# A change to a kernel

A Trainium2 kernel in Tile. Each change is traced through the code before it is run; then its result is given, and at the end why.

## The kernel

This version passes the check below. Parts that the changes do not touch are left out, as marked.

~~~python
import math
from contextlib import ExitStack
import numpy as np
import concourse.bass as bass
import concourse.tile as tile
from concourse import mybir
F32 = mybir.dt.float32
AF = mybir.ActivationFunctionType
ALU = mybir.AluOpType
AX = mybir.AxisListType
PSUM = bass.MemoryType.PSUM
B = 2
C = 512
CC = 4
HW = 1024
NP = 8
# ... lines 17 to 22 left out
    return np.concatenate([v, v], axis=0)
def _column(v):
    out = np.zeros((128, 1), np.float32)
    v = np.asarray(v).reshape(-1)
    if v.size == 1:
        out[:] = v
    else:
        out[: v.size, 0] = v
    return out
def _pack(parts):
    at, n = {}, 0
    for name, a in parts:
        at[name] = (n, a.shape[1])
        n += a.shape[1]
    return np.ascontiguousarray(np.concatenate([a for _, a in parts], axis=1)), at
# ... lines 38 to 43 left out
def constants():
    p = np.arange(128)
    px, py = (p % 32).astype(np.float32), (p // 32).astype(np.float32)
    neg_y = np.stack([-(py + 4.0 * c) for c in range(8)], axis=1).astype(np.float32)
    j = np.arange(64)
    gx, gy = (j % 8).astype(np.float32), (j // 8).astype(np.float32)
    gj = np.zeros((128, 64), np.float32)
    gj[0:16], gj[16:32] = gx, gy
    line = (2.0 * np.arange(32, dtype=np.float32) / np.float32(31) - 1.0).astype(np.float32)
# ... lines 53 to 58 stand in the diff
        ("minus", np.broadcast_to(np.array([0.0, -1.0], np.float32), (128, 2))),
        ("neg_xh", -px[:, None] - np.float32(0.5)),
        ("neg_yh", neg_y - np.float32(0.5)),
        ("gx", np.broadcast_to(gx, (128, 64))),
        ("gy", np.broadcast_to(gy, (128, 64))),
        ("gj", gj),
# ... lines 65 to 75 stand in the diff
    z = np.zeros
    parts = []
    for name in ("bn1_g", "bn1_b", "bn2_g", "bn2_b", "out_b", "mlp_b1", "mlp_b2"):
        parts.append((name, _per_partition(i["L0_conv_" + name])))
    parts.append(("odw", _twice(np.asarray(i["L0_conv_off_dw_w"]).reshape(64, 36))))
    parts.append(("odw_b", _twice(np.asarray(i["L0_conv_off_dw_b"]).reshape(64, 1))))
    for name in ("cpb_b1", "cpb_b3"):
        parts.append((name, _column(i["L0_conv_" + name])))
    for name in ("cpb_b2", "cpb_w3"):
        halves = np.asarray(i["L0_conv_" + name]).reshape(2, 64, 1)
        parts.append((name, np.concatenate([_twice(halves[0]), _twice(halves[1])], axis=1)))
    parts.append(("cpb_w1", np.asarray(i["L0_conv_cpb_w1"]).T))
    for name in ("dw_b", "pw_b", "dc_b", "ln_g", "ln_b", "a_dw_b", "a_pw_b"):
        parts.append((name, _per_partition(i["L1_conv_" + name])))
# ... lines 90 to 96 stand in the diff
        parts.append((name, _per_partition(i["L3_conv_" + name])))
    b_qkv = np.asarray(i["L3_conv_b_qkv"]).reshape(8, 3, 64)
    parts.append(("b_q", _per_partition(b_qkv[:, 0].reshape(-1))))
    parts.append(("b_k", _per_partition(b_qkv[:, 1].reshape(-1))))
    vec, vec_at = _pack(parts)
    cst, cst_at, taps = constants()
    off_pw = np.asarray(i["L0_conv_off_pw_w"])
# ... lines 104 to 110 left out
        for a in range(2):
            pw_all[64 * h : 64 * h + 64, 2 * h + a, :] = off_pw[a][:, None]
    vw = np.asarray(i["L0_conv_vw"])
    vw_stack = z((128, CC, 64), f)
# ... lines 115 to 121 stand in the diff
        "vec": vec,
        "cst": cst,
        "taps": taps,
        "qw": _pair_blocks(np.asarray(i["L0_conv_qw"])),
        "kw": _pair_blocks(np.asarray(i["L0_conv_kw"])),
# ... lines 127 to 147 left out
class Net:
    def __init__(self, ctx, tc, ins, vec_at, cst_at):
        self.tc, self.nc, self.ins = tc, tc.nc, ins
        self.vec_at, self.cst_at = vec_at, cst_at
        self.keep = ctx.enter_context(tc.tile_pool(name="keep", bufs=1))
        self.x = self.keep.tile([128, B, CC, HW], F32, name="x_all", tag="x_all")
        self.vec_t = self.load("vec", self.keep)
        self.cst_t = self.load("cst", self.keep)
    def load_x(self):
        for b in range(B):
            for cc in range(CC):
                queue = (self.nc.sync, self.nc.gpsimd)[cc % 2]
                rows = slice(128 * cc, 128 * cc + 128)
                queue.dma_start(out=self.x[:, b, cc, :], in_=self.ins["x"][b, rows, :])
    def load(self, name, pool):
        src = self.ins[name]
        t = pool.tile(list(src.shape), F32, name=name + "_t", tag=name)
        self.nc.sync.dma_start(out=t, in_=src)
        return t
# ... lines 167 to 171 left out
    def vec(self, name, i=0, rows=slice(None)):
        at = self.vec_at[name][0] + i
        return self.vec_t[rows, at : at + 1]
    def vecs(self, name):
        at, n = self.vec_at[name]
        return self.vec_t[:, at : at + n]
# ... lines 178 to 219 stand in the diff
    xnT = simT.rearrange("p (b q) (h c) -> p b (q h) c", b=B, c=C)
    with ExitStack() as ctx:
        w = net.pool(ctx, "qkv_w")
        ps = net.psum(ctx, "qkv_ps", 8)
        qw, kw, vw = (net.load(n, w) for n in ("qw", "kw", "vw"))
        pw_feat, pw_all = net.load("pw_feat", w), net.load("pw_all", w)
# ... lines 226 to 229 left out
        def bank(name):
            return ps.tile([128, 512], F32, name=name, tag="ps")
        with ExitStack() as part:
# ... lines 233 to 238 left out
            for p in range(NP):
                b, cc = divmod(p, CC)
                xn = tmp.tile([128, HW], F32, name="xn", tag="xn")
# ... lines 242 to 253 left out
                for q in range(2):
                    pt = bank("pt")
# ... lines 256 to 292 left out
                wts = tmp.tile([128, 8, 512], F32, name="wts", tag="wts", bufs=1)
                hx = tmp.tile([128, 512], F32, name="hx", tag="hx")
                t = tmp.tile([128, 512], F32, name="ht", tag="ht")
                hat(nc, hx, t, grid[0], net.cst("neg_xh"))
                for c in range(8):
                    t = tmp.tile([128, 512], F32, name="ht", tag="ht")
# ... lines 299 to 363 left out
            pos = tmp.tile([32, 64, 32], F32, name="pos", tag="pos")
# ... lines 365 to 377 left out
def biased_scores(net, q_pad, kbd, feat, w2, simT):
    nc = net.nc
    with ExitStack() as ctx:
        ctx.enter_context(net.tc.manual_schedule(engines={mybir.EngineType.PE}))
        small = net.pool(ctx, "cpb_w", 1)
        first = net.pool(ctx, "cpb_ab", 4)
# ... lines 384 to 386 left out
        ps_h = net.psum(ctx, "cpb_ps_h", 3)
# ... lines 388 to 403 left out
        parts = {}
# ... lines 405 to 439 left out
                ph = ps_h.tile([128, HW], F32, name="ph", tag="ph")
# ... lines 441 to 451 left out
            lo = lows.tile([128, HW], F32, name="lo", tag="lo")
            nc.scalar.activation(lo, phs[0], AF.Relu, bias=b2_lo)
            hi = highs.tile([128, HW], F32, name="hi", tag="hi")
# ... lines 455 to 457 left out
        def last_layer(sim, j, sums, n):
            for t in range(2):
                nc.tensor.matmul(
# ... lines 461 to 465 left out
                    skip_group_check=True,
                )
        def scores(p):
            sim = ps_sim.tile([128, HW], F32, name="sim", tag="sim")
            for n in range(2):
                for t in range(2):
                    nc.tensor.matmul(
# ... lines 473 to 477 left out
                        skip_group_check=True,
# ... lines 479 to 486 left out
        for p, j in groups:
# ... lines 488 to 492 left out
            for t in range(2):
                pair = [hidden(2 * p + t, j + k, t == 1 and k == 1) for k in range(2)]
                sums.append(second_layer(pair))
                if pending is not None:
                    last_layer(sim, pending[1], pending[2], t)
            if j == 0:
                if pending is not None:
                    store(pending[0], sim)
                sim = scores(p)
            pending = (p, j, sums)
# ... lines 503 to 653 stand in the diff
                    )
                else:
# ... lines 656 to 726 stand in the diff
            nc.vector.tensor_reduce(pooled[:, cc, 0:1], src, AX.X, ALU.max)
            nc.vector.tensor_reduce(pooled[:, cc, 1:2], src, AX.X, ALU.add)
            nc.vector.tensor_scalar(
                pooled[:, cc, 1:2], pooled[:, cc, 1:2], 1.0 / HW, None, ALU.mult
            )
            nc.vector.tensor_scalar(
# ... lines 733 to 735 left out
                net.vec("a_dw_b", cc),
                ALU.mult,
                ALU.add,
            )
        pg = bank("pg")
        for oc in range(CC):
# ... lines 742 to 748 stand in the diff
                )
        gs = tmp.tile([128, CC, 2], F32, name="gs", tag="gs")
        nc.vector.tensor_tensor(
            gs,
            pg[:, : 2 * CC].rearrange("p (c t) -> p c t", t=2),
# ... lines 754 to 780 stand in the diff
        nc.vector.tensor_copy(whole, inside)
        nc.vector.tensor_copy(first, whole)
        nc.vector.tensor_tensor(above, first, inside, ALU.is_gt)
# ... lines 784 to 790 stand in the diff
        nc.vector.tensor_tensor(away, at, first, ALU.subtract)
        near = []
        for k in range(2):
            t = new(f"near{k}")
            nc.scalar.activation(t, away, AF.Abs, bias=net.cst("minus")[:, k : k + 1])
            nc.scalar.activation(t, t, AF.Relu, bias=1.0, scale=-1.0)
            near.append(t)
        for k in range(4):
            dy, dx = divmod(k, 2)
# ... lines 800 to 899 stand in the diff
    nc.vector.tensor_scalar(pos, pos, 0.0, 10.0, ALU.max, ALU.mult)
    nc.vector.tensor_tensor(out, pos, tmp, ALU.add)
def layer2(net):
    nc, x = net.nc, net.x
    with ExitStack() as ctx:
        w = net.pool(ctx, "l2_w")
        tmp = net.pool(ctx, "l2_tmp", 2)
        ps = net.psum(ctx, "l2_ps", 6)
# ... lines 908 to 910 left out
        ones = w.tile([128, 128], F32, name="ones2", tag="ones2")
        nc.gpsimd.memset(ones, 1.0)
        def bank(name):
            return ps.tile([128, 512], F32, name=name, tag="ps")
# ... lines 915 to 976 left out
                norm = tmp.tile([128, 512], F32, name="norm", tag="norm")
# ... lines 978 to 989 left out
def layer3(net, out):
    nc, x = net.nc, net.x
    ident = net.cst("ident")
    scale = 64**-0.5
    with ExitStack() as ctx:
        w = net.pool(ctx, "l3_w")
        act = net.pool(ctx, "l3_act", 1)
        tmp = net.pool(ctx, "l3_tmp", 2)
        ps = net.psum(ctx, "l3_ps", 2)
        def banks(name):
            return ps.tile([128, HW], F32, name=name, tag="two")
# ... lines 1001 to 1011 left out
        mean = w.tile([128, B, CC], F32, name="mean", tag="mean")
# ... lines 1013 to 1040 left out
        add = w.tile([128, B, CC], F32, name="add", tag="add")
# ... lines 1042 to 1045 left out
        for b in range(B):
# ... lines 1047 to 1117 left out
            with net.tc.manual_schedule(engines={mybir.EngineType.PE}):
                ahead = probabilities(0, 0)
                for at_step, (hp, n, i) in enumerate(steps):
# ... lines 1121 to 1131 left out
                            pt = ps.tile([128, 512], F32, name="pt", tag="pt")
# ... lines 1133 to 1145 left out
                    po = ps.tile([128, 512], F32, name="po", tag="po")
                    for t in range(8):
                        for r, aT in zip((0, 64), aTs):
                            c0 = 128 * hp + r
                            nc.tensor.matmul(
# ... lines 1151 to 1155 left out
                                skip_group_check=True,
                            )
                    nc.vector.tensor_copy(o[:, hp, half(n)], po)
            for oc in range(CC):
# ... lines 1160 to 1169 left out
                y = tmp.tile([128, HW], F32, name="y", tag="y")
                nc.vector.scalar_tensor_tensor(
                    y, pf, net.vec("b_out", oc), x[:, b, oc, :], ALU.add, ALU.add
                )
                nc.sync.dma_start(out=out[b, 128 * oc : 128 * oc + 128, :], in_=y)
def program(tc, ins, out, vec_at, cst_at):
# ... lines 1176 to 1183 stand in the diff
    import concourse.bacc as _bacc
    from concourse.bass_utils import run_bass_kernel_spmd as _run
    arrays, vec_at, cst_at = layouts(inputs)
    nc = _bacc.Bacc("TRN2", target_bir_lowering=False, num_devices=1)
    ins = {
# ... lines 1189 to 1196 left out
~~~

## The check

Each version is built for the chip and then run in the instruction-level simulator with its race detector on. The run must end, and the outputs must be finite and agree with the reference within bounds. A version can fail by a data race, a semaphore race, a deadlock, NaN or inf, wrong values, a read of memory that it has not written, or a refusal by the build. The simulator fills memory that was never written with NaN and refuses most reads of bytes that still belong to an earlier tile. Tile gives a tile its slot at its first write; tiles of one tag take their slots in the order in which the code first writes them, while other ready work may be reordered; a deadlock over slots is found when the kernel is built.

## Change 1, to the kernel above

~~~diff
--- before.py
+++ after.py
@@ -53,6 +53,12 @@
     groups = np.zeros((128, 128), np.float32)
     for g in range(8):
         groups[16 * g : 16 * g + 16, 16 * g : 16 * g + 16] = 1.0 / 16
+    y, x = np.divmod(np.arange(HW), 32)
+    taps = np.zeros((HW, 9, 2), np.float32)
+    for k in range(9):
+        taps[:, k, 0] = y + k // 3 - 1
+        taps[:, k, 1] = x + k % 3 - 1
+    taps = taps.reshape(8, 128, 18).transpose(1, 0, 2).reshape(128, 144)
     parts = [
         ("ident", np.eye(128, dtype=np.float32)),
         ("groups", groups),
@@ -65,11 +71,6 @@
         ("line", np.broadcast_to(line, (128, 32))),
     ]
     packed, at = _pack(parts)
-    y, x = np.divmod(np.arange(HW), 32)
-    taps = np.zeros((18, HW), np.float32)
-    for k in range(9):
-        taps[2 * k] = y + k // 3 - 1
-        taps[2 * k + 1] = x + k % 3 - 1
     return packed, at, taps
 def layouts(i):
     f = np.float32
@@ -90,7 +91,10 @@
     dw = np.asarray(i["L1_conv_dw_w"]).reshape(2, 128, 9)
     parts.append(("dw", np.concatenate([dw[0], dw[1]], axis=1)))
     parts.append(("a_dw", _per_partition(np.asarray(i["L1_conv_a_dw_w"])[:, 0, 1, 1])))
-    parts.append(("off_b", _column(i["L1_conv_off_b"])))
+    off_b = np.zeros((128, 1), np.float32)
+    for r in (0, 32):
+        off_b[r : r + 18, 0] = np.asarray(i["L1_conv_off_b"])
+    parts.append(("off_b", off_b))
     parts.append(("bq", _column(i["L2_conv_bq"])))
     parts.append(("gamma", _column(i["L2_conv_gamma"])))
     for name in ("gn_scale", "gn_bias", "b_out"):
@@ -115,7 +119,7 @@
     for g in range(8):
         vw_stack[64 * (g % 2) : 64 * (g % 2) + 64, g // 2] = vw[g].T
     off_w = np.asarray(i["L1_conv_off_w"]).reshape(18, CC, 128, 9).transpose(2, 1, 3, 0)
-    dc_w = np.asarray(i["L1_conv_dc_w"]).reshape(C, CC, 128, 9).transpose(2, 1, 3, 0)
+    dc_w = np.asarray(i["L1_conv_dc_w"]).reshape(C, CC, 128, 9).transpose(2, 3, 1, 0)
     qkv = np.asarray(i["L3_conv_W_qkv"]).reshape(C, 8, 3, 64)
     arrays = {
         "x": np.asarray(i["x"]).reshape(B, C, HW),
@@ -178,42 +182,67 @@
     def cst(self, name, rows=slice(None)):
         at, n = self.cst_at[name]
         return self.cst_t[rows, at : at + n]
-    def pool(self, ctx, name, bufs=1):
-        return ctx.enter_context(self.tc.tile_pool(name=name, bufs=bufs))
-    def psum(self, ctx, name, bufs=1):
-        return ctx.enter_context(self.tc.tile_pool(name=name, bufs=bufs, space=PSUM))
+    def pool(self, ctx, name, bufs=1, **kw):
+        return ctx.enter_context(self.tc.tile_pool(name=name, bufs=bufs, **kw))
+    def psum(self, ctx, name, bufs=1, **kw):
+        return ctx.enter_context(self.tc.tile_pool(name=name, bufs=bufs, space=PSUM, **kw))
 def half(n):
     return slice(512 * n, 512 * n + 512)
+def weave(main, aside, first=0, every=1):
+    for i, _ in enumerate(main):
+        if i >= first and (i - first) % every == 0:
+            next(aside, None)
+    for _ in aside:
+        pass
 def hat(nc, out, tmp, src, neg_at):
     nc.scalar.activation(tmp, src, AF.Abs, bias=neg_at)
     nc.scalar.activation(out, tmp, AF.Relu, bias=1.0, scale=-1.0)
-def layer0(net):
-    nc, x = net.nc, net.x
+def layers0and1(net):
+    nc = net.nc
     bn = 1.0 / math.sqrt(1.0 + 1e-5)
-    with ExitStack() as l0:
-        sim_pool = net.pool(l0, "l0_sim")
+    s2 = net.keep.tile([128, CC], F32, name="s2", tag="s2")
+    nc.vector.tensor_scalar(s2, net.vecs("bn2_g"), bn, None, ALU.mult)
+    with ExitStack() as later:
+        scores = ExitStack()
+        sim_pool = net.pool(scores, "l0_sim", side="right")
         simT = sim_pool.tile([128, NP, HW], F32, name="simT", tag="simT")
         vbd = sim_pool.tile([128, NP, 128], F32, name="vbd", tag="vbd")
         out_w = net.load("out_w", sim_pool)
-        s2 = sim_pool.tile([128, CC], F32, name="s2", tag="s2")
-        nc.vector.tensor_scalar(s2, net.vecs("bn2_g"), bn, None, ALU.mult)
         with ExitStack() as l0a:
             big = net.pool(l0a, "l0_q")
             q_pad = big.tile([128, NP, 34, 34], F32, name="q_pad", tag="q_pad")
             kbd = big.tile([128, NP, 128], F32, name="kbd", tag="kbd")
-            dram = l0a.enter_context(
-                net.tc.tile_pool(name="cpb_dram", bufs=1, space=bass.MemoryType.DRAM)
-            )
+            dram = net.pool(l0a, "cpb_dram", space=bass.MemoryType.DRAM)
             feat = dram.tile([32, 2048], F32, name="feat_d", tag="feat_d")
             w2 = net.load("w2", big)
             queries_keys_values(net, bn, simT, q_pad, kbd, vbd, feat)
             biased_scores(net, q_pad, kbd, feat, w2, simT)
+        later.enter_context(net.tc.manual_schedule(engines={mybir.EngineType.PE}))
         with ExitStack() as l0b:
-            wts = net.pool(l0b, "l0_mlp_w")
-            mlp_w1 = net.load("mlp_w1", wts)
-            mlp_w2 = net.load("mlp_w2", wts)
-            softmax_values(net, simT, vbd, out_w)
-            mlp(net, s2, mlp_w1, mlp_w2)
+            mlp = Mlp(net, l0b, s2)
+            soft = net.pool(scores, "att_tmp", 2, side="right")
+            with ExitStack() as ctx:
+                ps = net.psum(ctx, "att_ps", 4)
+                for _ in softmax_values(net, 0, simT, vbd, soft, ps):
+                    pass
+            mlp.open_psum(l0b)
+            with ExitStack() as ctx:
+                ps = net.psum(ctx, "att_ps1", 1)
+                project(net, 0, simT, out_w, mlp.bank)
+                weave(mlp.run(0), softmax_values(net, 1, simT, vbd, soft, ps), 1, 3)
+                project(net, 1, simT, out_w, mlp.bank)
+            scores.close()
+            features = Features(net, later)
+            with ExitStack() as ctx:
+                ps = net.psum(ctx, "ft_ps0", 2)
+                weave(mlp.run(1), features.run(0, ps), 4, 1)
+        with ExitStack() as l1:
+            deform = Deform(net, l1, features)
+            with ExitStack() as ctx:
+                ps = net.psum(ctx, "ft_ps1", 1)
+                weave(deform.run(0), features.run(1, ps), 10, 2)
+            for _ in deform.run(1):
+                pass
 def queries_keys_values(net, bn, simT, q_pad, kbd, vbd, feat):
     nc, x = net.nc, net.x
     ident = net.cst("ident")
@@ -503,151 +532,172 @@
         for n in range(2):
             last_layer(sim, pending[1], pending[2], n)
         store(NP - 1, sim)
-def softmax_values(net, simT, vbd, out_w):
+def softmax_values(net, b, simT, vbd, tmp, ps):
+    nc = net.nc
+    ident = net.cst("ident")
+    def banks(name):
+        return ps.tile([128, HW], F32, name=name, tag="two")
+    def attention(p):
+        pt = banks("pt").rearrange("p (h j) -> p h j", j=64)
+        for c in range(8):
+            nc.tensor.transpose(
+                pt[:, 2 * c : 2 * c + 2, :].rearrange("p h j -> p (h j)"),
+                simT[:, p, 128 * c : 128 * c + 128],
+                ident,
+            )
+        m = tmp.tile([128, 16], F32, name="m", tag="m")
+        nc.vector.tensor_reduce(m, pt, AX.X, ALU.max)
+        e = tmp.tile([128, 16, 64], F32, name="e", tag="e")
+        nc.vector.tensor_tensor(e, pt, m.unsqueeze(2).to_broadcast([128, 16, 64]), ALU.subtract)
+        nc.scalar.activation(e, e, AF.Exp)
+        s = tmp.tile([128, 16], F32, name="s", tag="s")
+        nc.vector.tensor_reduce(s, e, AX.X, ALU.add)
+        nc.vector.reciprocal(s, s)
+        nc.vector.tensor_tensor(e, e, s.unsqueeze(2).to_broadcast([128, 16, 64]), ALU.mult)
+        return e
+    def values(p, e):
+        pb = banks("pb")
+        for c in range(8):
+            nc.tensor.transpose(
+                pb[:, 128 * c : 128 * c + 128],
+                e[:, 2 * c : 2 * c + 2, :].rearrange("p h j -> p (h j)"),
+                ident,
+            )
+        at = tmp.tile([128, HW], F32, name="at", tag="at")
+        nc.scalar.copy(at, pb)
+        return at
+    def product(p, at):
+        po = banks("po")
+        for n in range(2):
+            nc.tensor.matmul(
+                po[:, half(n)], lhsT=vbd[:, p, :], rhs=at[:, half(n)], start=True, stop=True
+            )
+        nc.vector.tensor_copy(simT[:, p, :], po)
+    first = CC * b
+    ahead = attention(first)
+    yield
+    for p in range(first, first + CC):
+        now = ahead
+        if p + 1 < first + CC:
+            ahead = attention(p + 1)
+            yield
+        at = values(p, now)
+        yield
+        product(p, at)
+        yield
+def project(net, b, simT, out_w, bank):
     nc, x = net.nc, net.x
-    ident = net.cst("ident")
-    with ExitStack() as ctx:
-        tmp = net.pool(ctx, "att_tmp", 2)
-        ps_t = net.psum(ctx, "att_ps_t", 2)
-        ps_o = net.psum(ctx, "att_ps_o", 4)
-        for p in range(NP):
-            b, cc = divmod(p, CC)
-            pt = ps_t.tile([128, 16, 64], F32, name="pt", tag="pt")
-            for c in range(8):
-                nc.tensor.transpose(
-                    pt[:, 2 * c : 2 * c + 2, :].rearrange("p h j -> p (h j)"),
-                    simT[:, p, 128 * c : 128 * c + 128],
-                    ident,
-                )
-            m = tmp.tile([128, 16], F32, name="m", tag="m")
-            nc.vector.tensor_reduce(m, pt, AX.X, ALU.max)
-            e = tmp.tile([128, 16, 64], F32, name="e", tag="e")
-            nc.vector.tensor_tensor(e, pt, m.unsqueeze(2).to_broadcast([128, 16, 64]), ALU.subtract)
-            nc.scalar.activation(e, e, AF.Exp)
-            s = tmp.tile([128, 16], F32, name="s", tag="s")
-            nc.vector.tensor_reduce(s, e, AX.X, ALU.add)
-            nc.vector.reciprocal(s, s)
-            nc.vector.tensor_tensor(e, e, s.unsqueeze(2).to_broadcast([128, 16, 64]), ALU.mult)
-            pb = ps_t.tile([128, HW], F32, name="pb", tag="pt")
-            for c in range(8):
-                nc.tensor.transpose(
-                    pb[:, 128 * c : 128 * c + 128],
-                    e[:, 2 * c : 2 * c + 2, :].rearrange("p h j -> p (h j)"),
-                    ident,
-                )
-            at = tmp.tile([128, HW], F32, name="at", tag="at")
-            nc.scalar.copy(at, pb)
-            for n in range(2):
-                po = ps_o.tile([128, 512], F32, name="po", tag="po")
-                nc.tensor.matmul(po, lhsT=vbd[:, p, :], rhs=at[:, half(n)], start=True, stop=True)
-                nc.vector.tensor_copy(simT[:, p, half(n)], po)
-            if cc == CC - 1:
-                for oc in range(CC):
-                    for n in range(2):
-                        po = ps_o.tile([128, 512], F32, name="po", tag="po")
-                        for k in range(CC):
-                            nc.tensor.matmul(
-                                po,
-                                lhsT=out_w[:, k, 128 * oc : 128 * oc + 128],
-                                rhs=simT[:, CC * b + k, half(n)],
-                                start=(k == 0),
-                                stop=(k == CC - 1),
-                            )
-                        xt = x[:, b, oc, half(n)]
-                        nc.vector.scalar_tensor_tensor(
-                            xt, po, net.vec("out_b", oc), xt, ALU.add, ALU.add
-                        )
-def mlp(net, s2, mlp_w1, mlp_w2):
-    nc, x = net.nc, net.x
-    with ExitStack() as ctx:
-        xp = net.pool(ctx, "mlp_x", 2)
-        hp = net.pool(ctx, "mlp_h", 20)
-        ps_h = net.psum(ctx, "mlp_ps_h", 4)
-        ps_o = net.psum(ctx, "mlp_ps_o", 4)
-        for t in range(4):
-            b, n = divmod(t, 2)
-            xn = xp.tile([128, CC, 512], F32, name="xn2", tag="xn2")
+    for oc in range(CC):
+        for n in range(2):
+            po = bank("po")
+            for k in range(CC):
+                nc.tensor.matmul(
+                    po,
+                    lhsT=out_w[:, k, 128 * oc : 128 * oc + 128],
+                    rhs=simT[:, CC * b + k, half(n)],
+                    start=(k == 0),
+                    stop=(k == CC - 1),
+                )
+            xt = x[:, b, oc, half(n)]
+            nc.vector.scalar_tensor_tensor(xt, po, net.vec("out_b", oc), xt, ALU.add, ALU.add)
+class Mlp:
+    LAG = 2
+    def __init__(self, net, ctx, s2):
+        self.net, self.s2 = net, s2
+        w = net.pool(ctx, "mlp_w")
+        self.xp = net.pool(ctx, "mlp_x", 2)
+        self.hp = net.pool(ctx, "mlp_h", self.LAG + 3)
+        self.w1, self.w2 = net.load("mlp_w1", w), net.load("mlp_w2", w)
+    def open_psum(self, ctx):
+        self.acc = self.net.psum(ctx, "mlp_acc", 1)
+        self.ps = self.net.psum(ctx, "mlp_ps", 2)
+    def bank(self, name):
+        return self.ps.tile([128, 512], F32, name=name, tag="ps")
+    def run(self, b):
+        net, nc, x = self.net, self.net.nc, self.net.x
+        for n in range(2):
+            xn = self.xp.tile([128, CC, 512], F32, name="xn2", tag="xn2")
             for cc in range(CC):
                 nc.vector.tensor_scalar(
                     xn[:, cc, :],
                     x[:, b, cc, half(n)],
-                    s2[:, cc : cc + 1],
+                    self.s2[:, cc : cc + 1],
                     net.vec("bn2_b", cc),
                     ALU.mult,
                     ALU.add,
                 )
+            accs = [
+                self.acc.tile([128, 512], F32, name="acc", tag=f"acc{oc}") for oc in range(CC)
+            ]
             hs = []
+            def add(m):
+                for oc in range(CC):
+                    nc.tensor.matmul(
+                        accs[oc],
+                        lhsT=self.w2[:, m, 128 * oc : 128 * oc + 128],
+                        rhs=hs[m],
+                        start=(m == 0),
+                        stop=(m == 15),
+                    )
             for m in range(16):
-                ph = ps_h.tile([128, 512], F32, name="ph", tag="ph")
+                ph = self.bank("ph")
                 for k in range(CC):
                     nc.tensor.matmul(
                         ph,
-                        lhsT=mlp_w1[:, k, 128 * m : 128 * m + 128],
+                        lhsT=self.w1[:, k, 128 * m : 128 * m + 128],
                         rhs=xn[:, k, :],
                         start=(k == 0),
                         stop=(k == CC - 1),
                     )
-                h = hp.tile([128, 512], F32, name="h", tag="h")
+                h = self.hp.tile([128, 512], F32, name="h", tag="h")
                 nc.scalar.activation(h, ph, AF.Gelu, bias=net.vec("mlp_b1", m))
                 hs.append(h)
+                if m >= self.LAG:
+                    add(m - self.LAG)
+                yield
+            for m in range(16 - self.LAG, 16):
+                add(m)
             for oc in range(CC):
-                po = ps_o.tile([128, 512], F32, name="po", tag="po")
-                for m in range(16):
-                    nc.tensor.matmul(
-                        po,
-                        lhsT=mlp_w2[:, m, 128 * oc : 128 * oc + 128],
-                        rhs=hs[m],
-                        start=(m == 0),
-                        stop=(m == 15),
-                    )
                 xt = x[:, b, oc, half(n)]
                 nc.vector.scalar_tensor_tensor(
-                    xt, po, net.vec("mlp_b2", oc), xt, ALU.add, ALU.add
-                )
-def layer1(net):
-    nc = net.nc
-    with ExitStack() as ctx:
-        w = net.pool(ctx, "l1_w")
-        off_w = net.load("off_w", w)
-        taps = net.load("taps", w)
-        dc_w = w.tile([128, CC, 9, C], F32, name="dc_w_t", tag="dc_w")
-        for cc in range(CC):
-            nc.sync.dma_start(out=dc_w[:, cc, :, :], in_=net.ins["dc_w"][:, cc, :, :])
-        ones = w.tile([128, 128], F32, name="ones", tag="ones")
-        nc.gpsimd.memset(ones, 1.0 / C)
-        d_pad = w.tile([128, CC, 34, 34], F32, name="d_pad", tag="d_pad")
-        nc.gpsimd.memset(d_pad, 0.0)
-        gate = w.tile([128, B, CC], F32, name="gate", tag="gate")
-        pos = w.tile([18, 2, 512], F32, name="pos18", tag="pos18")
-        dram = ctx.enter_context(
-            net.tc.tile_pool(name="l1_dram", bufs=B, space=bass.MemoryType.DRAM)
+                    xt, accs[oc], net.vec("mlp_b2", oc), xt, ALU.add, ALU.add
+                )
+SHIFTS = (35, 36, 69, 70)
+FIRSTS = 34 * 30 + 31
+class Features:
+    def __init__(self, net, ctx):
+        self.net, nc = net, net.nc
+        w = net.pool(ctx, "ft_w", side="right")
+        self.tmp = net.pool(ctx, "ft_tmp", side="right")
+        self.small = net.pool(ctx, "ft_small", B, side="right")
+        self.ctx = ctx
+        self.dram = net.pool(ctx, "l1_dram", B, space=bass.MemoryType.DRAM)
+        self.pw_w, self.a_pw_w, self.off_w, self.taps = (
+            net.load(n, w) for n in ("pw_w", "a_pw_w", "off_w", "taps")
         )
-        for b in range(B):
-            corners = dram.tile([FIRSTS, 4 * C], F32, name="corners", tag="corners")
-            features(net, b, d_pad, corners, gate, off_w, taps, pos)
-            deform(net, b, d_pad, corners, gate, dc_w, ones, pos)
-SHIFTS = (0, 1, 32, 33)
-FIRSTS = HW - 33
-def features(net, b, d_pad, corners, gate, off_w, taps, pos):
-    nc, x = net.nc, net.x
-    ident = net.cst("ident")
-    with ExitStack() as ctx:
-        tmp = net.pool(ctx, "ft")
-        ps = net.psum(ctx, "ft_ps", 8)
-        pw_w, a_pw_w = net.load("pw_w", tmp), net.load("a_pw_w", tmp)
+        self.x_pad = w.tile([128, 34, 34], F32, name="x_pad", tag="x_pad")
+        nc.gpsimd.memset(self.x_pad, 0.0)
+        self.d_pad, self.corners, self.gate, self.idx, self.wts = {}, {}, {}, {}, {}
+    def run(self, b, ps):
+        net, nc, x, tmp = self.net, self.net.nc, self.net.x, self.tmp
+        ident = net.cst("ident")
         def bank(name):
             return ps.tile([128, 512], F32, name=name, tag="ps")
-        x_pad = tmp.tile([128, 2, 34, 34], F32, name="x_pad", tag="x_pad")
-        nc.gpsimd.memset(x_pad, 0.0)
+        pads = net.pool(self.ctx, f"ft_pad{b}", side="right")
+        d_pad = pads.tile([128, CC, 34, 34], F32, name="d_pad", tag="d_pad")
+        nc.gpsimd.memset(d_pad, 0.0)
+        self.d_pad[b] = d_pad
+        corners = self.dram.tile([FIRSTS, 4 * C], F32, name="corners", tag="corners")
+        self.corners[b] = corners
         dw = tmp.tile([128, 2, 32, 32], F32, name="dw", tag="dw")
         for cc in range(2):
             nc.scalar.copy(
-                x_pad[:, cc, 1:33, 1:33], x[:, b, cc, :].rearrange("p (y x) -> p y x", x=32)
+                self.x_pad[:, 1:33, 1:33], x[:, b, cc, :].rearrange("p (y x) -> p y x", x=32)
             )
             acc = dw[:, cc, :, :]
             for t in range(9):
                 ky, kx = divmod(t, 3)
-                view = x_pad[:, cc, ky : ky + 32, kx : kx + 32]
+                view = self.x_pad[:, ky : ky + 32, kx : kx + 32]
                 if t == 0:
                     nc.vector.tensor_scalar(
                         acc, view, net.vec("dw", 9 * cc), net.vec("dw_b", cc), ALU.mult, ALU.add
@@ -656,71 +706,86 @@
                     nc.vector.scalar_tensor_tensor(
                         acc, view, net.vec("dw", 9 * cc + t), acc, ALU.mult, ALU.add
                     )
+        yield
+        self.channel_gate(b, bank)
+        yield
         flat = dw.rearrange("p c y x -> p c (y x)")
-        dT = tmp.tile([128, 8, C], F32, name="dT", tag="dT")
         for oc in range(CC):
-            d = tmp.tile([128, HW], F32, name="d", tag="d", bufs=2)
             stats = tmp.tile([128, 2, nc.vector.BN_STATS_DIM], F32, name="stats", tag="stats", bufs=2)
             for n in range(2):
                 pd = bank("pd")
                 for k in range(2):
                     nc.tensor.matmul(
                         pd,
-                        lhsT=pw_w[:, k, 128 * oc : 128 * oc + 128],
+                        lhsT=self.pw_w[:, k, 128 * oc : 128 * oc + 128],
                         rhs=flat[:, k, half(n)],
                         start=(k == 0),
                         stop=(k == 1),
                     )
-                nc.scalar.activation(d[:, half(n)], pd, AF.Identity, bias=net.vec("pw_b", oc))
-                nc.vector.bn_stats(stats[:, n, :], d[:, half(n)])
+                d = d_pad[:, oc, 1 + 16 * n : 17 + 16 * n, 1:33]
+                nc.scalar.activation(
+                    d,
+                    pd.rearrange("p (y x) -> p y x", x=32),
+                    AF.Identity,
+                    bias=net.vec("pw_b", oc),
+                )
+                nc.vector.bn_stats(stats[:, n, :], d)
+                yield
             mv = tmp.tile([128, 2], F32, name="mv", tag="mv", bufs=2)
             nc.vector.bn_aggr(mv, stats)
             rstd = tmp.tile([128, 1], F32, name="rstd", tag="rstd", bufs=2)
             nc.vector.tensor_scalar(rstd, mv[:, 1:2], 1e-5, None, ALU.add)
             nc.scalar.activation(rstd, rstd, AF.Sqrt)
             nc.vector.reciprocal(rstd, rstd)
+            d = d_pad[:, oc, 1:33, 1:33]
             nc.vector.tensor_scalar(d, d, mv[:, 0:1], rstd, ALU.subtract, ALU.mult)
-            nc.gpsimd.tensor_copy(
-                d_pad[:, oc, 1:33, 1:33], d.rearrange("p (y x) -> p y x", x=32)
-            )
-            for g in range(2):
-                pt = bank("pt")
-                for c in range(4):
-                    at = 512 * g + 128 * c
-                    nc.tensor.transpose(pt[:, 128 * c : 128 * c + 128], d[:, at : at + 128], ident)
-                nc.scalar.copy(
-                    dT[:, 4 * g : 4 * g + 4, 128 * oc : 128 * oc + 128],
-                    pt.rearrange("p (c k) -> p c k", k=128),
-                )
+        yield
         rows = corners.rearrange("r (s c) -> r s c", c=C)
-        for s, shift in enumerate(SHIFTS):
-            last = FIRSTS - 896 + shift
-            nc.sync.dma_start(out=rows[: 128 - shift, s, :], in_=dT[shift:, 0, :])
-            nc.sync.dma_start(
-                out=rows[128 - shift : 896 - shift, s, :].rearrange("(t p) c -> p t c", p=128),
-                in_=dT[:, 1:7, :],
-            )
-            nc.sync.dma_start(out=rows[896 - shift :, s, :], in_=dT[:last, 7, :])
-        for n in range(2):
-            po = bank("po")
-            for t in range(9):
-                ky, kx = divmod(t, 3)
-                for cc in range(CC):
+        flat = d_pad.rearrange("p c y x -> p c (y x)")
+        for c in range(9):
+            pt = bank("pt")
+            for oc in range(CC):
+                nc.tensor.transpose(
+                    pt[:, 128 * oc : 128 * oc + 128], flat[:, oc, 128 * c : 128 * c + 128], ident
+                )
+            dT = tmp.tile([128, C], F32, name="dT", tag="dT", bufs=3)
+            nc.scalar.copy(dT, pt)
+            for s, shift in enumerate(SHIFTS):
+                lo, hi = max(0, shift - 128 * c), min(128, FIRSTS + shift - 128 * c)
+                at = 128 * c - shift
+                nc.sync.dma_start(out=rows[at + lo : at + hi, s, :], in_=dT[lo:hi, :])
+            if c % 2 == 1:
+                yield
+        po = bank("po")
+        for t in range(9):
+            ky, kx = divmod(t, 3)
+            for cc in range(CC):
+                for n in range(2):
                     nc.tensor.matmul(
-                        po[:18, :].rearrange("p (y x) -> p y x", x=32),
-                        lhsT=off_w[:, cc, t, :],
+                        po[32 * n : 32 * n + 18, :].rearrange("p (y x) -> p y x", x=32),
+                        lhsT=self.off_w[:, cc, t, :],
                         rhs=d_pad[:, cc, 16 * n + ky : 16 * n + ky + 16, kx : kx + 32],
                         start=(t == 0 and cc == 0),
                         stop=(t == 8 and cc == CC - 1),
-                    )
-            nc.vector.scalar_tensor_tensor(
-                pos[:, n, :],
-                po[:18, :],
-                net.vec("off_b", rows=slice(0, 18)),
-                taps[:, half(n)],
+                        skip_group_check=True,
+                    )
+            if t < 8:
+                yield
+        pos = tmp.tile([64, 512], F32, name="pos18", tag="pos18")
+        for r in (0, 32):
+            nc.vector.tensor_scalar(
+                pos[r : r + 18, :],
+                po[r : r + 18, :],
+                net.vec("off_b", rows=slice(r, r + 18)),
+                None,
                 ALU.add,
-                ALU.add,
-            )
+            )
+        yield
+        self.samples(b, pos, bank)
+    def channel_gate(self, b, bank):
+        net, nc, x, tmp = self.net, self.net.nc, self.net.x, self.tmp
+        gate = self.small.tile([128, CC], F32, name="gate", tag="gate")
+        self.gate[b] = gate
         pooled = tmp.tile([128, 2, 2], F32, name="pooled", tag="pooled")
         for cc in range(2):
             src = x[:, b, 2 + cc, :]
@@ -742,7 +807,7 @@
             for k in range(2):
                 nc.tensor.matmul(
                     pg[:, 2 * oc : 2 * oc + 2],
-                    lhsT=a_pw_w[:, k, 128 * oc : 128 * oc + 128],
+                    lhsT=self.a_pw_w[:, k, 128 * oc : 128 * oc + 128],
                     rhs=pooled[:, k, :],
                     start=(k == 0),
                     stop=(k == 1),
@@ -754,27 +819,30 @@
             net.vecs("a_pw_b").unsqueeze(2).to_broadcast([128, CC, 2]),
             ALU.add,
         )
-        nc.vector.tensor_tensor(gate[:, b, :], gs[:, :, 0], gs[:, :, 1], ALU.add)
-        nc.scalar.activation(gate[:, b, :], gate[:, b, :], AF.Sigmoid)
-def sampling(net, pos, idx, wts):
-    nc = net.nc
-    ident = net.cst("ident")
-    with ExitStack() as ctx:
-        tmp = net.pool(ctx, "smp_tmp")
-        ps = net.psum(ctx, "smp_ps")
-        pp = ps.tile([128, 8, 9, 2], F32, name="pp", tag="pp")
+        nc.vector.tensor_tensor(gate, gs[:, :, 0], gs[:, :, 1], ALU.add)
+        nc.scalar.activation(gate, gate, AF.Sigmoid)
+    def samples(self, b, pos, bank):
+        net, nc, tmp = self.net, self.net.nc, self.tmp
+        ident = net.cst("ident")
+        idx = self.small.tile([128, 8, 9], mybir.dt.int32, name="idx", tag="idx")
+        wts = self.small.tile([128, 8, 9, 4], F32, name="wts", tag="wts")
+        self.idx[b], self.wts[b] = idx, wts
+        pp = bank("pp")
         for c in range(8):
             n, at = divmod(128 * c, 512)
+            r = 32 * n
             nc.tensor.transpose(
-                pp[:, c, :, :].rearrange("p k a -> p (k a)"),
-                pos[:, n, at : at + 128],
-                ident[:18, :18],
+                pp[:, 18 * c : 18 * c + 18],
+                pos[r : r + 18, at : at + 128],
+                ident[r : r + 18, r : r + 18],
             )
         shape = [128, 8, 9, 2]
         def new(name, dtype=F32):
             return tmp.tile(shape, dtype, name=name, tag=name)
         at = new("at")
-        nc.vector.tensor_copy(at, pp)
+        nc.vector.tensor_tensor(
+            at.rearrange("p c k a -> p (c k a)"), pp[:, :144], self.taps, ALU.add
+        )
         inside, first, above = new("inside"), new("first"), new("above")
         whole = new("whole", mybir.dt.int32)
         nc.vector.tensor_scalar(inside, at, 0.0, 30.0, ALU.max, ALU.min)
@@ -784,7 +852,7 @@
         nc.vector.tensor_tensor(first, first, above, ALU.subtract)
         row = tmp.tile([128, 8, 9], F32, name="row", tag="row")
         nc.vector.scalar_tensor_tensor(
-            row, first[:, :, :, 0], 32.0, first[:, :, :, 1], ALU.mult, ALU.add
+            row, first[:, :, :, 0], 34.0, first[:, :, :, 1], ALU.mult, ALU.add
         )
         nc.vector.tensor_copy(idx, row)
         away = new("away")
@@ -800,100 +868,132 @@
             nc.vector.tensor_tensor(
                 wts[:, :, :, k], near[dy][:, :, :, 0], near[dx][:, :, :, 1], ALU.mult
             )
-def deform(net, b, d_pad, corners, gate, dc_w, ones, pos):
-    nc, x = net.nc, net.x
-    ident = net.cst("ident")
-    with ExitStack() as ctx:
-        at = net.pool(ctx, "df_at")
-        idx = at.tile([128, 8, 9], mybir.dt.int32, name="idx", tag="idx")
-        wts = at.tile([128, 8, 9, 4], F32, name="wts", tag="wts")
-        sampling(net, pos, idx, wts)
-        got = net.pool(ctx, "df_got", 4)
-        sp = net.pool(ctx, "df_smp", 2)
-        tmp = net.pool(ctx, "df_tmp", 2)
-        ps_acc = net.psum(ctx, "df_acc", 1)
-        ps_s = net.psum(ctx, "df_s", 2)
-        ps_t = net.psum(ctx, "df_t", 2)
-        for n in range(2):
-            def sample(k):
-                out = sp.tile([128, CC, 512], F32, name="smp", tag="smp")
-                for q in range(4):
-                    c = 4 * n + q
-                    g = got.tile([128, 4, C], F32, name="got", tag="got")
-                    nc.gpsimd.indirect_dma_start(
-                        out=g.rearrange("p s c -> p (s c)"),
-                        out_offset=None,
-                        in_=corners[:, :],
-                        in_offset=bass.IndirectOffsetOnAxis(ap=idx[:, c, k : k + 1], axis=0),
-                    )
-                    t = tmp.tile([128, C], F32, name="mix", tag="mix", bufs=3)
-                    nc.scalar.activation(t, g[:, 0, :], AF.Copy, scale=wts[:, c, k, 0:1])
-                    for s in range(1, 4):
-                        nc.vector.scalar_tensor_tensor(
-                            t, g[:, s, :], wts[:, c, k, s : s + 1], t, ALU.mult, ALU.add
-                        )
-                    pt = ps_t.tile([128, CC, 128], F32, name="pt", tag="pt")
-                    for cc in range(CC):
-                        nc.tensor.transpose(
-                            pt[:, cc, :], t[:, 128 * cc : 128 * cc + 128], ident
-                        )
-                    nc.scalar.copy(out[:, :, 128 * q : 128 * q + 128], pt)
-                return out
-            accs = [
-                ps_acc.tile([128, 512], F32, name="acc", tag=f"acc{oc}") for oc in range(CC)
-            ]
-            def convolve(k, smp):
-                for cc in range(CC):
-                    for oc in range(CC):
-                        nc.tensor.matmul(
-                            accs[oc],
-                            lhsT=dc_w[:, cc, k, 128 * oc : 128 * oc + 128],
-                            rhs=smp[:, cc, :],
-                            start=(k == 0 and cc == 0),
-                            stop=(k == 8 and cc == CC - 1),
-                        )
-            ahead = sample(0)
-            for k in range(9):
-                now = ahead
-                if k < 8:
-                    ahead = sample(k + 1)
-                convolve(k, now)
-            dc = tmp.tile([128, CC, 512], F32, name="dc", tag="dc", bufs=1)
-            for oc in range(CC):
-                nc.scalar.activation(
-                    dc[:, oc, :], accs[oc], AF.Identity, bias=net.vec("dc_b", oc)
-                )
-            mean = ps_s.tile([128, 512], F32, name="mean", tag="psm")
-            for oc in range(CC):
-                nc.tensor.matmul(
-                    mean, lhsT=ones, rhs=dc[:, oc, :], start=(oc == 0), stop=(oc == CC - 1)
-                )
-            var = ps_s.tile([128, 512], F32, name="var", tag="psm")
-            for oc in range(CC):
-                nc.vector.tensor_tensor(dc[:, oc, :], dc[:, oc, :], mean, ALU.subtract)
-                sq = tmp.tile([128, 512], F32, name="sq", tag="ht")
-                nc.scalar.activation(sq, dc[:, oc, :], AF.Square)
-                nc.tensor.matmul(var, lhsT=ones, rhs=sq, start=(oc == 0), stop=(oc == CC - 1))
-            rstd = tmp.tile([128, 512], F32, name="rstd", tag="hx")
-            nc.vector.tensor_scalar(rstd, var, 1e-5, None, ALU.add)
-            nc.scalar.activation(rstd, rstd, AF.Sqrt)
-            nc.vector.reciprocal(rstd, rstd)
-            for oc in range(CC):
-                t = dc[:, oc, :]
-                nc.vector.tensor_tensor(t, t, rstd, ALU.mult)
-                nc.scalar.activation(
-                    t, t, AF.Sigmoid, bias=net.vec("ln_b", oc), scale=net.vec("ln_g", oc)
-                )
-                nc.vector.tensor_tensor(
-                    t.rearrange("p (y x) -> p y x", x=32),
-                    t.rearrange("p (y x) -> p y x", x=32),
-                    d_pad[:, oc, 1 + 16 * n : 17 + 16 * n, 1:33],
-                    ALU.mult,
-                )
-                xt = x[:, b, oc, half(n)]
+class Deform:
+    KEPT = 2
+    def __init__(self, net, ctx, features):
+        self.net, self.f = net, features
+        nc = net.nc
+        w = net.pool(ctx, "df_w")
+        self.got = net.pool(ctx, "df_got", 4)
+        self.sp = net.pool(ctx, "df_smp", 2)
+        self.tmp = net.pool(ctx, "df_tmp", 1)
+        self.wt = net.pool(ctx, "df_wt", 2)
+        self.ps_acc = net.psum(ctx, "df_acc", 1)
+        self.ps_t = net.psum(ctx, "df_t", 2)
+        self.ps_s = net.psum(ctx, "df_s", 1)
+        self.kept = {}
+        for k in range(self.KEPT):
+            t = w.tile([128, CC, C], F32, name="dc_w_t", tag=f"dc_w{k}")
+            nc.sync.dma_start(out=t, in_=net.ins["dc_w"][:, k, :, :])
+            self.kept[k] = t
+        self.ones = w.tile([128, 128], F32, name="ones", tag="ones")
+        nc.gpsimd.memset(self.ones, 1.0 / C)
+    def weights(self, k):
+        if k in self.kept:
+            return self.kept[k]
+        t = self.wt.tile([128, CC, C], F32, name="dc_w_t", tag="dc_w")
+        self.net.nc.sync.dma_start(out=t, in_=self.net.ins["dc_w"][:, k, :, :])
+        return t
+    def run(self, b):
+        net, nc, x = self.net, self.net.nc, self.net.x
+        ident = net.cst("ident")
+        corners, idx, wts = self.f.corners[b], self.f.idx[b], self.f.wts[b]
+        def sample(n, k, q, out):
+            c = 4 * n + q
+            g = self.got.tile([128, 4, C], F32, name="got", tag="got")
+            nc.gpsimd.indirect_dma_start(
+                out=g.rearrange("p s c -> p (s c)"),
+                out_offset=None,
+                in_=corners[:, :],
+                in_offset=bass.IndirectOffsetOnAxis(ap=idx[:, c, k : k + 1], axis=0),
+            )
+            t = g[:, 0, :]
+            nc.scalar.activation(t, t, AF.Copy, scale=wts[:, c, k, 0:1])
+            for s in range(1, 4):
                 nc.vector.scalar_tensor_tensor(
-                    xt, t, gate[:, b, oc : oc + 1], xt, ALU.add, ALU.mult
-                )
+                    t, g[:, s, :], wts[:, c, k, s : s + 1], t, ALU.mult, ALU.add
+                )
+            pt = self.ps_t.tile([128, CC, 128], F32, name="pt", tag="pt")
+            for cc in range(CC):
+                nc.tensor.transpose(pt[:, cc, :], t[:, 128 * cc : 128 * cc + 128], ident)
+            nc.scalar.copy(out[:, :, 128 * q : 128 * q + 128], pt)
+        def new():
+            return self.sp.tile([128, CC, 512], F32, name="smp", tag="smp")
+        taps = [(n, k) for n in range(2) for k in range(9)]
+        ahead, w_ahead = new(), self.weights(0)
+        for q in range(4):
+            sample(0, 0, q, ahead)
+        norm = None
+        for at, (n, k) in enumerate(taps):
+            now, w = ahead, w_ahead
+            if k == 0:
+                accs = [
+                    self.ps_acc.tile([128, 512], F32, name="acc", tag=f"acc{oc}")
+                    for oc in range(CC)
+                ]
+            if at + 1 < len(taps):
+                ahead, w_ahead = new(), self.weights(taps[at + 1][1])
+            for cc in range(CC):
+                for oc in range(CC):
+                    nc.tensor.matmul(
+                        accs[oc],
+                        lhsT=w[:, cc, 128 * oc : 128 * oc + 128],
+                        rhs=now[:, cc, :],
+                        start=(k == 0 and cc == 0),
+                        stop=(k == 8 and cc == CC - 1),
+                    )
+                if at + 1 < len(taps):
+                    sample(*taps[at + 1], cc, ahead)
+                if norm is not None:
+                    next(norm, None)
+                yield
+            if k == 8:
+                norm = self.normalize(b, n, accs)
+                next(norm)
+        for _ in norm:
+            pass
+    def normalize(self, b, n, accs):
+        net, nc, x = self.net, self.net.nc, self.net.x
+        d_pad, gate = self.f.d_pad[b], self.f.gate[b]
+        dc = self.tmp.tile([128, CC, 512], F32, name="dc", tag="dc")
+        for oc in range(CC):
+            nc.scalar.activation(dc[:, oc, :], accs[oc], AF.Identity, bias=net.vec("dc_b", oc))
+        yield
+        mean = self.ps_s.tile([128, 512], F32, name="mean", tag="psm")
+        for oc in range(CC):
+            nc.tensor.matmul(
+                mean, lhsT=self.ones, rhs=dc[:, oc, :], start=(oc == 0), stop=(oc == CC - 1)
+            )
+        yield
+        for oc in range(CC):
+            nc.vector.tensor_tensor(dc[:, oc, :], dc[:, oc, :], mean, ALU.subtract)
+        yield
+        var = self.ps_s.tile([128, 512], F32, name="var", tag="psm")
+        for oc in range(CC):
+            sq = self.tmp.tile([128, 512], F32, name="sq", tag="sq", bufs=2)
+            nc.scalar.activation(sq, dc[:, oc, :], AF.Square)
+            nc.tensor.matmul(
+                var, lhsT=self.ones, rhs=sq, start=(oc == 0), stop=(oc == CC - 1)
+            )
+            yield
+        rstd = self.tmp.tile([128, 512], F32, name="rstd", tag="rstd")
+        nc.vector.tensor_scalar(rstd, var, 1e-5, None, ALU.add)
+        nc.scalar.activation(rstd, rstd, AF.Sqrt)
+        nc.vector.reciprocal(rstd, rstd)
+        for oc in range(CC):
+            t = dc[:, oc, :]
+            nc.vector.tensor_tensor(t, t, rstd, ALU.mult)
+            nc.scalar.activation(
+                t, t, AF.Sigmoid, bias=net.vec("ln_b", oc), scale=net.vec("ln_g", oc)
+            )
+            nc.vector.tensor_tensor(
+                t.rearrange("p (y x) -> p y x", x=32),
+                t.rearrange("p (y x) -> p y x", x=32),
+                d_pad[:, oc, 1 + 16 * n : 17 + 16 * n, 1:33],
+                ALU.mult,
+            )
+            xt = x[:, b, oc, half(n)]
+            nc.vector.scalar_tensor_tensor(xt, t, gate[:, oc : oc + 1], xt, ALU.add, ALU.mult)
 def delu(nc, out, tmp, pos):
     nc.vector.tensor_scalar(tmp, pos, 0.0, None, ALU.min)
     nc.scalar.activation(tmp, tmp, AF.Exp, scale=10.0)
@@ -1176,8 +1276,7 @@
     with ExitStack() as ctx:
         net = Net(ctx, tc, ins, vec_at, cst_at)
         net.load_x()
-        layer0(net)
-        layer1(net)
+        layers0and1(net)
         layer2(net)
         layer3(net, out)
 def kernel(**inputs):
~~~

### Trace

1. The diff, in order.
   - `constants`: `taps` becomes [128, 144], position-major.
   - `layouts`: `off_b` is written at rows 0..17 and 32..49; `dc_w` becomes [128, 9, CC, C].
   - `pool`/`psum` take `side`; `weave` interleaves generators.
   - `layers0and1`: right-side pools, and PE in program order from `later.enter_context(...)`.
   - `softmax_values`, `project`, `Mlp` become generators or classes, with PSUM tags "two", "ps", `acc0..3`.
   - `Features`: `SHIFTS` (35, 36, 69, 70), `FIRSTS` 1051, `d_pad` normalised in place, offset convolution into two partition ranges of one bank, `pp` from `bank`.
   - `Deform`: `dc_w` slices stream through two slots; normalisation is interleaved.

2. PSUM banks by phase. `att_ps` has 4 slots of 4 KiB, so 8 banks, and closes before `open_psum`. Then 4 `acc` + 2 `ps` + one "two" slot (2 banks) = 8. With `ft_ps0`: 6 + 2 = 8. Deform: 4 + 2 + 1, plus `ft_ps1` with 1, = 8. All fit.

3. SBUF with Deform open, in bytes per partition.
   - Keep: x 32768, vec about 608, cst 491 columns = 1964, s2 padded to 32; about 35400.
   - Right: `ft_w` 4096 + 4096 + 2592 + 576 + 4624 ≈ 16000. `ft_tmp` 8192 + 6144 + 2048 + 8×576 + 288 + small ≈ 21600. `ft_small` ≈ 2944. Two `d_pad` 36992. Sum 77536.
   - Deform: 16896 + 32768 + 16384 + 14336 + 16384 = 96768.
   - Total about 209700 against about 208 KiB. About 3 KiB remain, so it fits.

4. Do the single-slot tags lock PE order? In `att_ps1` the order is pt(p+1), pb(p), po(p). Each is read by `tensor_reduce`/`tensor_tensor`, `scalar.copy` or `tensor_copy`, and none of these waits on a later PE instruction. `e` has two slots: e(p+2) is written after `values(p)` has issued the reads of e(p). `ft_ps1` holds `po` over nine taps, with no other `bank` call before its two `tensor_scalar` reads. No cycle.

5. `Mlp`: `hp` has 5 slots. h(5) needs h(0) free, and `add(0)` is issued at m=2. At m=15 `add(13)` is issued, then 14 and 15. The next `acc` tiles wait only for the `scalar_tensor_tensor` reads. Closed.

6. Deform slots. At at=0 w(1) is a kept tile; at=1 takes wt(2), at=2 wt(3), at=3 wt(4), whose slot belonged to w(2), last read by matmuls issued at at=2. `smp` also alternates over two. At k=8 `next(norm)` issues the four reads of `accs` before n=1 takes them again. `psm` has one slot: `var` follows the subtractions that read `mean`. Closed.

7. Corner rows. Pixel (y, x) sits at flat 34(y+1)+x+1 = 34y+x+35, so row 34y+x takes shifts 35, 36, 69, 70. For c=0, s=0: lo=35, hi=128, rows 0..92. For c=4, shift 70: lo=0, hi=128, rows 442..569. For c=8, shift 35: hi=62, rows 989..1050; shift 70: hi=97, rows 954..1050. Largest index 34·30+30 = 1050 < 1051. All rows are written, and the border comes from the memset. The 34.0 multiplier matches.

8. Ordering between batches. `features.run(0)` starts after `mlp.run(0)` finished x[0]; `features.run(1)` runs beside `deform.run(0)`, which writes x[0] only. `d_pad[1]`, `idx[1]` and `wts[1]` are set before `deform.run(1)` begins, since `weave` drains the aside generator. Closed.

9. `bn_stats` now takes a strided [128, 16, 32] input. It covers 512 elements in a single stats record; the Trainium skill does not say whether a 3-D input is limited. It remains a small build risk.

10. Offset convolution: `po[32 * n : 32 * n + 18, :]` with K=128. Both n use all rows and differ in column tile: quadrant 0 and quadrant 1 of one bank. Do the two `start` flags erase each other? The Trainium skill's PSUM page makes a clear cover the bank times the quadrants written, so quadrant 0 and quadrant 1 are independent. Different column tiles may also share a bank at once. Closed.

11. `pos` has 64 rows, with rows 0..17 and 32..49 written. The transposes read exactly those, with `ident[r : r + 18, r : r + 18]`, the identity block on the same partitions. `pp` columns 0..143 are all written before `pp[:, :144]` is read. Tap layout is column 18c+2k+a on both sides. Values and indices are right.

12. The same transposes, taken by array position. For c=0..3, r=0: K=18 on rows starting at partition 0, row tile 0. For c=4..7, r=32: operands start at partition 32, row tile 32. Output is `pp[:, 18 * c : 18 * c + 18]`, all 128 partitions, 18 fp32 columns, in one bank from `bank("pp")`. c=3 writes columns 54..71 and c=4 writes 72..89: disjoint columns, same bank, same four quadrants.

13. What orders c=3 against c=4? Both are TensorE instructions, adjacent in the PE stream, with no semaphore between them; nothing on another engine stands between. Their reads of `pos` wait on two `tensor_scalar` writes, and once the r=32 write is done both are ready. The TensorE page says row tiles overlap, starting about 4 ns apart. The PSUM page says different row tiles may not access one bank at the same time, that column disjointness does not help, and that software must synchronise them. Tile gives two TensorE instructions queue order only, which suffices except across row tiles. The removed code had `pos[:, n, at : at + 128]` with `ident[:18, :18]`, row tile 0 for all eight, so the exposure is new.

14. Could anything hide it? PE order from `manual_schedule` is issue order. `weave` cannot separate them, since `samples` contains no yield. It occurs in both `features.run(0)` and `features.run(1)`.

15. Weighing. Slots, banks, space, indices and values close. One place does not: c=3 and c=4 write one PSUM bank from two row tiles with nothing ordering them, on every schedule. The lesser risk is the 3-D `bn_stats` operand. The forecast is an unordered access of the PSUM-bank kind, with the reservation that the detector might accept the queue order of TensorE.

Verdict before the run: it fails with a data race (chance of passing: 45 in 100).

### Result

The version failed with a data race.

~~~text
PsumBankConflict: PSUM bank conflict (core 0): PE WRITE(pp_14130) and the earlier PE WRITE(pp_14130) both use PSUM bank 7, partitions 0-31, and nothing orders them: the earlier instruction is PE instruction #6248 and engine PE is only synchronized with PE instructions through #6236. PSUM collision: two Tensor Engine matmuls from different row tiles (stationary operands at SBUF partitions 0 and 32, tiling mode 32x128) write the same PSUM bank quadrant (partitions 0-127 and 0-127) without ordering. The PE array runs different row tiles of one tiling mode concurrently; on trn2 this is NRT error 1004 (PSUM_COLLISION) at 4 or more fp32 columns per matmul and silently wrong sums at 1-2 columns.
Prior Instruction I-14134 :  PE Matmult out=[dt.float32@pp_14130_set+54:[[512, 128], [1, 18]]] in=[dt.float32@cst_t_61_set:[[491, 18], [1, 18]], dt.float32@pos18_14114_set+384:[[512, 18], [1, 128]]] start_tensor_calc=True stop_tensor_calc=True is_transpose=True tile_size=(32, 128) tile_position=(0, 0) 
Current Instruction I-14135 :  PE Matmult wait:S[DVE_49]>=2020 out=[dt.float32@pp_14130_set+72:[[512, 128], [1, 18]]] in=[dt.float32@cst_t_61_set+15744:[[491, 18], [1, 18]], dt.float32@pos18_14114_set+16384:[[512, 18], [1, 128]]] start_tensor_calc=True stop_tensor_calc=True is_transpose=True tile_size=(32, 128) tile_position=(32, 0) 
~~~

## Trying a fix

Steps 12 and 13 found this: I-14134 writes `pp` at column 54 from row tile 0 and I-14135 writes column 72 from row tile 32, unordered. Here each row tile gets its own PSUM tile. With one `ft_ps1` slot, half 0 must be read before half 1 is written.

~~~diff
--- before.py
+++ after.py
@@ -828,20 +828,23 @@
         wts = self.small.tile([128, 8, 9, 4], F32, name="wts", tag="wts")
         self.idx[b], self.wts[b] = idx, wts
-        pp = bank("pp")
-        for c in range(8):
-            n, at = divmod(128 * c, 512)
-            r = 32 * n
-            nc.tensor.transpose(
-                pp[:, 18 * c : 18 * c + 18],
-                pos[r : r + 18, at : at + 128],
-                ident[r : r + 18, r : r + 18],
-            )
         shape = [128, 8, 9, 2]
         def new(name, dtype=F32):
             return tmp.tile(shape, dtype, name=name, tag=name)
         at = new("at")
-        nc.vector.tensor_tensor(
-            at.rearrange("p c k a -> p (c k a)"), pp[:, :144], self.taps, ALU.add
-        )
+        for n in range(2):
+            r = 32 * n
+            pp = bank("pp")
+            for c in range(4):
+                nc.tensor.transpose(
+                    pp[:, 18 * c : 18 * c + 18],
+                    pos[r : r + 18, 128 * c : 128 * c + 128],
+                    ident[r : r + 18, r : r + 18],
+                )
+            nc.vector.tensor_tensor(
+                at[:, 4 * n : 4 * n + 4, :, :].rearrange("p c k a -> p (c k a)"),
+                pp[:, :72],
+                self.taps[:, 72 * n : 72 * n + 72],
+                ALU.add,
+            )
         inside, first, above = new("inside"), new("first"), new("above")
         whole = new("whole", mybir.dt.int32)
~~~

Under `ft_ps0` the two `pp` tiles have separate banks. Under `ft_ps1` the second waits for the `tensor_tensor` that reads the first, and that read needs no later PE instruction, so the fixed PE order does not deadlock. Each half covers 72 columns of `at` and `taps`, 144 together, and no space is added. The remaining risk is a fault in `Deform` or the second batch that this one hid. Chance of passing: 85 in 100.

The patched version passed the check.

The patched version passed, though it was not run on a chip. The patch cures the fault: under `ft_ps1` the bank is written again only after VectorE has read the first half, and under `ft_ps0`, with two slots, the second half either takes the other bank or takes the first half's slot only after VectorE has read it. It keeps the two partition ranges of `pos`. It gives up any overlap of the two transpose groups under `ft_ps1` and issues one more `tensor_tensor` per batch. No printed place needs the same mend.

## Why change 1 failed

The Trainium skill's PSUM page decides the case: different row tiles may not access one PSUM bank at the same time, and software must order them. Before the change all eight transposes read `pos[:, n, at : at + 128]` with `ident[:18, :18]`, hence one row tile.

A chip could be harmed where the two overlap in time: each transpose writes 18 fp32 columns, and both sources give error 1004 from 4 columns up.

The trace in hindsight. The forecast was right, and steps 12 and 13 decided it.

Step 13's "with no semaphore between them" holds as an ordering claim: I-14135 carries `wait:S[DVE_49]>=2020`, which waits on VectorE and orders nothing against I-14134.

The result settles the reservation in step 15: the checker does not accept TensorE queue order here. Step 9's `bn_stats` doubt also closes for the build and simulator, since the patched version keeps that line. Step 3 took the width of `vec` and the shapes of `pw_w` and `a_pw_w` from left-out lines. The message reports one pair, so of step 14's two occurrences it confirms only one. Step 1 is wrong about `project`: it contains no yield and is a plain function, neither a generator nor a class.

To carry over. When a change moves the operands of small-K TensorE instructions to other start partitions, list the row tile of each instruction that writes a given PSUM bank. Writes from two different row tiles of one tiling mode into the same bank and quadrant need an ordering between them, or separate banks, even when their columns are disjoint and they stand in queue order.
